# A change to a kernel

A Trainium2 kernel in raw Bass. Each change is traced through the code before it is run; then its result is given, and at the end why.

## The inputs

From the reference program:

~~~python
kernel_name = 'mk_macaron_d1_jaxref_r8_386d3d'
_drawn_inputs = setup_inputs
def setup_inputs(seed: int=0):
    np.random.seed(seed)
    _w = jnp.asarray
    def _L0_attn_setup():
        import jax, jax.numpy as jnp
        import numpy as np
        HEADS = 16
        DIM_HEADS = 64
        NUM_BUCKETS = 32
        MAX_DISTANCE = 128
        def _relative_position_bucket(rel_pos, num_buckets=NUM_BUCKETS, max_distance=MAX_DISTANCE):
            n = jnp.maximum(-rel_pos, 0)
            max_exact = num_buckets // 2
            is_small = n < max_exact
            nf = jnp.maximum(n, 1).astype(jnp.float32)
            val_if_large = max_exact + (jnp.log(nf / max_exact) / np.log(max_distance / max_exact) * (num_buckets - max_exact)).astype(jnp.int32)
            val_if_large = jnp.minimum(val_if_large, num_buckets - 1)
            return jnp.where(is_small, n, val_if_large)
        key = jax.random.key(seed)
        ks = jax.random.split(key, 6)
        B, N, D = (2, 256, 128)
        inner = HEADS * DIM_HEADS
        x = jax.random.normal(ks[0], (B, N, D), dtype=jnp.float32)
        Wq = jax.random.normal(ks[1], (D, inner), dtype=jnp.float32) * 0.02
        Wkv = jax.random.normal(ks[2], (D, 2 * DIM_HEADS), dtype=jnp.float32) * 0.02
        Wout = jax.random.normal(ks[3], (inner, D), dtype=jnp.float32) * 0.02
        bout = jnp.zeros((D,), dtype=jnp.float32)
        rel_emb = jax.random.normal(ks[4], (NUM_BUCKETS, HEADS), dtype=jnp.float32) * 0.02
        return {'x': x, 'Wq': Wq, 'Wkv': Wkv, 'Wout': Wout, 'bout': bout, 'rel_emb': rel_emb}
    _L0_attn_in = _L0_attn_setup()
    def _L0_ffn_setup():
        import jax, jax.numpy as jnp
        import numpy as np
        E = 8
        K = 2
        D = 128
        key = jax.random.key(seed)
        k0, k1, k2, k3 = jax.random.split(key, 4)
        x = jax.random.normal(k0, (2, 256, D), dtype=jnp.float32)
        gate_w = jax.random.normal(k1, (D, E), dtype=jnp.float32) * 0.02
        fc_w = jax.random.normal(k2, (E, D, 4 * D), dtype=jnp.float32) * 0.02
        proj_w = jax.random.normal(k3, (E, 4 * D, D), dtype=jnp.float32) * 0.02
        return {'x': x, 'gate_w': gate_w, 'fc_w': fc_w, 'proj_w': proj_w}
    _L0_ffn_in = _L0_ffn_setup()
    _d = {'L0_attn_x': _L0_attn_in['x'], 'L0_attn_Wq': _L0_attn_in['Wq'], 'L0_attn_Wkv': _L0_attn_in['Wkv'], 'L0_attn_Wout': _L0_attn_in['Wout'], 'L0_attn_bout': _L0_attn_in['bout'], 'L0_attn_rel_emb': _L0_attn_in['rel_emb'], 'L0_ffn_gate_w': _L0_ffn_in['gate_w'], 'L0_ffn_fc_w': _L0_ffn_in['fc_w'], 'L0_ffn_proj_w': _L0_ffn_in['proj_w']}
    _x0 = _d['L0_attn_x']
    _d['L0_attn_x'] = jax.random.normal(jax.random.fold_in(jax.random.key(seed), 1), (8, 512, 128), dtype=_x0.dtype)
    del _x0
    return _d
def setup_inputs(seed=0):
    import zlib
    import numpy as np
    out = dict(_drawn_inputs(seed))
    spreads = {'L0_attn_bout': (0.0, 0.1)}
    factors = {'L0_attn_Wq': 8.0, 'L0_attn_Wkv': 3.43, 'L0_attn_Wout': 3.478, 'L0_attn_rel_emb': 8.0}
    for name, (base, spread) in spreads.items():
        noise = np.random.default_rng([zlib.crc32(name.encode()), seed]).standard_normal(out[name].shape)
        drawn = base * np.exp(spread * noise) if base else spread * noise
        out[name] = jnp.asarray(drawn.astype(out[name].dtype))
    for name, factor in factors.items():
        out[name] = (out[name] * factor).astype(out[name].dtype)
    return out
~~~

## The kernel

This version passes the check below. Parts that the changes do not touch are left out, as marked.

~~~python
from contextlib import ExitStack
import math
import numpy as np
import concourse.bass as bass
from concourse import mybir
P = 128
D = 128
BATCH, SEQ = 8, 512
TILES = BATCH * SEQ // P
E, TOPK, F = 8, 2, 512
FC = F // P
ETILES = TILES * TOPK + E
PAIRS = TILES * TOPK
H, DH = 16, 64
HG, NG = 4, 4
QT = SEQ // P
BUCKETS, MAX_DISTANCE = 32, 128
RING = 8
EPS = 1e-5
ROWS = TILES * P
W = D + 2
NOWHERE = 1.0e5
GROUPS = [range(0, 8), range(8, 16), range(16, 24), range(24, 28), range(28, 30), range(30, 32)]
PIECES = [range(t, min(t + QT, group[-1] + 1)) for group in GROUPS for t in group[::QT]]
FILLS = 17
MASKED = -3.0e38
GROUP = QT * (QT + 1) // 2
PERIOD = NG * GROUP + 2
LEAD = 0.7
S_FIX = 1.1
HOP = {"same": 0.12, "other": 0.07, "pe": 0.22, "landing": 3.0}
# ... lines 32 to 35 left out
ALU = mybir.AluOpType
ACT = mybir.ActivationFunctionType
AX = mybir.AxisListType.X
ds = bass.ds
def bucket(n):
    exact = BUCKETS // 2
    if n < exact:
        return n
    large = exact + int(math.log(n / exact) / math.log(MAX_DISTANCE / exact) * (BUCKETS - exact))
    return min(large, BUCKETS - 1)
def bucket_runs():
    runs = []
    for n in range(SEQ):
        if runs and runs[-1][0] == bucket(n):
            runs[-1][2] = n + 1
        else:
            runs.append([bucket(n), n, n + 1])
    return runs
def build(nc, x, Wq, Wkv, Wout, bout, rel_emb, gate_w, fc_w, proj_w, out):
    ctx = ExitStack()
    with ctx:
        def sb(name, shape, dt=F32):
            return ctx.enter_context(nc.sbuf_tensor(name, shape, dt))
        def sem(name):
            return ctx.enter_context(nc.semaphore(name))
        xn_dram = nc.dram_tensor("xn_dram", [ROWS, D], F32).ap()
        slot_dram = nc.dram_tensor("slot_dram", [E * ROWS + P, W], F32).ap()
        y1_dram = nc.dram_tensor("y1_dram", [ETILES * P, D], F32).ap()
        y2_dram = nc.dram_tensor("y2_dram", [TILES * P * TOPK, D], F32).ap()
        ROW = SEQ + P
        bias_dram = nc.dram_tensor("bias_dram", [H, P, ROW], F32).ap()
        x_sb = sb("x_sb", [P, TILES, D])
        ident = sb("ident", [P, P])
        ones_bf = sb("ones_bf", [P, P], BF16)
        before = sb("before", [P, P], BF16)
# ... lines 71 to 75 left out
        gate_sb = sb("gate_sb", [P, E])
# ... lines 77 to 97 left out
        with ffn:
            def fb(name, shape, dt=F32):
                return ffn.enter_context(nc.sbuf_tensor(name, shape, dt))
# ... lines 101 to 146 left out
        with att:
            def ab(name, shape, dt=F32):
                return att.enter_context(nc.sbuf_tensor(name, shape, dt))
# ... lines 150 to 175 left out
        bank = [ctx.enter_context(nc.psum_tensor(f"bank{i}", [P, 512], F32)) for i in range(8)]
# ... lines 177 to 204 left out
        var2, ln2, xn2_done, xnT2_ps, xnT2_sb, logit2_ps, logit2_sb = (
            sem(n) for n in ("var2", "ln2", "xn2_done", "xnT2_ps", "xnT2_sb", "logit2_ps", "logit2_sb"))
        hot2_done, exp2_done, prefix2_ps, pos2_done = (sem(n) for n in ("hot2_done", "exp2_done", "prefix2_ps", "pos2_done"))
        base2_done = sem("base2_done")
        comb1, combined = sem("comb1"), sem("combined")
        weights_done, pool_comb, pool_combined = sem("weights_done"), sem("pool_comb"), sem("pool_combined")
        xa_done, misc_ps, misc_hi, misc_free, proj_ps, proj_done, s_ps, s_done, exp_done, rsum_done, norm_done = (
            sem(n) for n in ("xa_done", "misc_ps", "misc_hi", "misc_free", "proj_ps", "proj_done", "s_ps", "s_done", "exp_done",
                             "rsum_done", "norm_done"))
        pt_ps, pt_act, pt_dve, av_ps, bout_done, ot_done, v_done = (
            sem(n) for n in ("pt_ps", "pt_act", "pt_dve", "av_ps", "bout_done", "ot_done", "v_done"))
        block = ctx.enter_context(nc.Block())
        LAST = ETILES + 5
        def landed(r, k):
            return (r * ETILES // 4 + k // 4 + 1) * 16
        carriers = {}
        def apart(eng):
            eng.reg_alu(carriers[eng], carriers[eng], 1, op=ALU.bitwise_and)
        def carrier(eng):
            carriers[eng] = eng.alloc_register("carrier")
            eng.reg_mov(carriers[eng], 1)
        def carried(eng):
            eng.wait_ge(const_done, carriers[eng])
        def on(k, lag):
            return 0 <= k - lag < ETILES
        NU = NG * QT
        NB = NG * QT * (QT + 1) // 2
        BACK_BANK = [bank[5], bank[6]]
        FREE_BANKS = {"front": [bank[0], bank[1], bank[7]], "turned": [bank[2], bank[3], bank[4]]}
        def blk(n, jj):
            g, t = divmod(n, QT)
            return g * (QT * (QT + 1) // 2) + t * (t + 1) // 2 + jj
        def earlier(b, n, k):
            return (b, n - k) if n >= k else (b - 1, n - k + NU)
        def attention_tasks():
            tasks = {}
            def task(name, cost, needs, takes=None, frees=None):
                tasks[name] = (cost, needs, takes, frees)
            for b in range(BATCH):
                for q in range(QT):
                    task(("GA", b, q), {"pool": 2.6}, [("CB", b - 1, q // 2)])
                for z in range(2):
                    task(("CB", b, z), {"dve": 1.6}, [("GA", b, 2 * z), ("GA", b, 2 * z + 1)])
                task(("LS", b), {"dve": 2.6}, [("CB", b, 0), ("CB", b, 1), ("LN", b - 1)])
                task(("LA", b), {"act": 3.4}, [("LS", b)])
                task(("LN", b), {"dve": 2.0}, [("xT", b - 1), ("LA", b)])
                task(("BO", b), {"pool": 1.3}, [("LN", b)])
                task(("xT", b), {"pe": 0.45}, [("LN", b)], "front")
                task(("xTh", b), {"act": 0.48}, [("xT", b), ("Q", b - 2, NG - 1, 1), ("V", b - 2), ("K", b - 2)])
                task(("xTl", b), {"dve": 0.6}, [("xTh", b)], None, ("xT", b))
                task(("K", b), {"pe": 0.7}, [("xTl", b)], "front")
                task(("KH", b), {"act": 0.48}, [("K", b)] + [("S", b - 2, NU - 1, h) for h in range(HG)])
                task(("KL", b), {"dve": 0.6}, [("KH", b)], None, ("K", b))
                task(("V", b), {"pe": 1.1}, [("xTl", b)], "front")
                task(("VC", b), {"act": 0.3}, [("V", b), ("AV", b - 2, NU - 1)], None, ("V", b))
                for g in range(NG):
                    for c in range(2):
# ... lines 262 to 265 left out
                for n in range(NU):
                    g, t = divmod(n, QT)
                    for h in range(HG):
                        task(("S", b, n, h), {"pe": (0.24, 0.24, 0.34, 0.46)[t]},
                             [("KL", b), ("QL", b, g, h // 2), ("T", *earlier(b, n, 8), t)], "front")
                        task(("TTR", b, n, h), {"dve": (0.28, 0.41, 0.55, 0.68)[t]}, [("S", b, n, h), ("EXP", *earlier(b, n, 2), h)],
                             None, ("S", b, n, h))
                        task(("EXP", b, n, h), {"act": (0.385, 0.49, 0.6, 0.71)[t]}, [("TTR", b, n, h), ("R", *earlier(b, n, 8))])
                    task(("R", b, n), {"dve": 0.12}, [("EXP", b, n, h) for h in range(HG)] + [("N", *earlier(b, n, 8))])
                    task(("N", b, n), {"pool": (1.04, 1.9, 2.75, 3.6)[t]}, [("R", b, n)])
                    for jj in range(t + 1):
                        task(("T", b, n, jj), {"pe": 0.44}, [("N", b, n)], "turned")
                        task(("TC", b, n, jj), {"act": 0.48, "dve": 0.6}, [("T", b, n, jj), ("AV", *ring_user(b, n, jj))],
                             None, ("T", b, n, jj))
                    task(("AV", b, n), {"pe": 0.47 * (t + 1) + 0.2}, [("TC", b, n, jj) for jj in range(t + 1)] +
                         ([("VC", b)] if n == 0 else []) + [("YA", *earlier(b, n, 2))])
                    task(("O", b, n), {"act": 0.36}, [("AV", b, n), ("Y", *earlier(b, n, 2))])
                    task(("Y", b, n), {"pe": 0.45}, [("O", b, n)])
                    task(("YA", b, n), {"dve": 0.25}, [("Y", b, n), ("BO", b)])
                for q in range(QT):
                    task(("ST", b * QT + q), {"dve": 0.25}, [("YA", b, NU - QT + q)])
            for i, group in enumerate(GROUPS):
                task(("V2", i), {"dve": 1.7}, [("ST", t) for t in group])
                task(("A2", i), {"act": 3.4}, [("V2", i)])
                task(("I2", i), {"dve": 1.0}, [("A2", i)] + [("SC", t - 2 * QT) for t in group])
                for t in group:
                    task(("X2", t), {"dve": 0.34}, [("I2", i)])
                    task(("SC", t), {"pool": 2.6}, [("B2", i, 1)])
                mine = [m for m, piece in enumerate(PIECES) if piece[0] in group]
                for m in mine:
                    task(("T2", m), {"pe": 0.5}, [("X2", t) for t in PIECES[m]], "front")
                    task(("C2", m), {"act": 0.48}, [("T2", m), ("L2", m - 1)], None, ("T2", m))
                    task(("L2", m), {"pe": 0.6}, [("C2", m)], "front")
                    task(("G2", m), {"dve": 0.2}, [("L2", m), ("H2", i - 1, 1)], None, ("L2", m))
                task(("H2", i, 0), {"dve": 1.2}, [("G2", m) for m in mine] + [("B2", i - 1, 1), ("W3", i - 1)])
                task(("H2", i, 1), {"dve": 1.6}, [("H2", i, 0)])
                task(("W2", i), {"act": 0.25}, [("H2", i, 1)])
                task(("W3", i), {"dve": 0.6}, [("W2", i)])
                task(("P2", i), {"pe": 0.3}, [("H2", i, 1)], "front")
                task(("B2", i, 0), {"dve": 1.5}, [("P2", i)], None, ("P2", i))
                task(("B2", i, 1), {"dve": 1.2}, [("B2", i, 0)])
            return {k: (cost, [x for x in needs if x in tasks], takes, frees) for k, (cost, needs, takes, frees) in tasks.items()}
        def ring_user(b, n, jj):
            i = b * NB + blk(n, jj) - RING
            b2, i2 = divmod(i, NB)
            return (b2, [m for m in range(NU) if blk(m, m % QT) >= i2][0])
        def pre_at(group, kind):
            pace = 0.3 if group[-1] >= TILES - QT else 1.0
            b, t = divmod(group[-1], QT)
            return wanted_at(("YA", b, NU - QT + t)) + pace * {
                "ST": 0.0, "V2": 1.0, "A2": 1.1, "I2": 8.0, "X2": 15.0, "T2": 15.0, "C2": 15.1, "L2": 16.5, "G2": 16.6, "H2": 20.0, "P2": 21.1,
                "W2": 21.2, "W3": 24.0, "B2": 28.0, "SC": 36.0}[kind]
        def wanted_at(task):
            kind, b = task[0], task[1]
            at = b * PERIOD
            if kind in ("V2", "A2", "I2", "H2", "W2", "W3", "P2", "B2"):
                return pre_at(GROUPS[b], kind) + (task[2] if kind in ("H2", "B2") else 0)
            if kind in ("T2", "C2", "L2", "G2"):
                group = [group for group in GROUPS if PIECES[b][0] in group][0]
                return pre_at(group, kind) - (group[-1] - PIECES[b][-1])
            if kind in ("ST", "X2", "SC"):
                group = [group for group in GROUPS if b in group][0]
                return pre_at(group, kind) - (group[-1] - b)
            if kind in ("S", "TTR", "EXP", "R", "N"):
                g, t = divmod(task[2], QT)
                weight = [S_FIX + x + 1 for x in range(QT)]
                passed = sum(weight[:t]) + weight[t] * ((task[3] + 0.5) / HG if len(task) > 3 else 1.0)
                return at + (g - LEAD) * GROUP + GROUP * passed / sum(weight) + {"S": 0.0, "TTR": 0.2, "EXP": 0.4, "R": 0.5, "N": 0.6}[kind]
            if kind in ("T", "TC", "AV", "O", "Y", "YA"):
# ... lines 335 to 400 left out
        ORDER, BANK_OF, TAKEN_FROM = attention_order()
        def counted(engine, kinds, each=1):
            out, total = {}, 0
            for k in ORDER[engine]:
                if k[0] in kinds:
                    total += each(k) if callable(each) else each
                    out[k] = total
            return out
        MISC_PS, S_PS, PT_PS = counted("pe", ("xT", "K", "V", "Q")), counted("pe", ("S",)), counted("pe", ("T",))
        AV_PS, PROJ_PS = counted("pe", ("AV",)), counted("pe", ("Y",))
        MISC_HI = counted("act", ("xTh", "KH", "QH"), lambda k: 2 if k[0] == "QH" else 1)
        V_DONE, EXP_DONE, OT_DONE = counted("act", ("VC",)), counted("act", ("EXP",)), counted("act", ("O",))
        PT_ACT, PT_DVE = counted("act", ("TC",)), counted("dve", ("TC",))
        MISC_FREE, S_DONE, RSUM = counted("dve", ("xTl", "KL", "QL")), counted("dve", ("TTR",)), counted("dve", ("R",))
        XA_DONE, PROJ_DONE = counted("dve", ("LN",), QT), counted("dve", ("YA",))
        NORM, BOUT = counted("pool", ("N",)), counted("pool", ("BO",))
        YG_DONE = counted("dve", ("CB",), 2)
        XN2_DONE = counted("dve", ("X2",))
        XNT2_PS, XNT2_SB, LOGIT2_PS, LOGIT2_SB = counted("pe", ("T2",)), counted("act", ("C2",)), counted("pe", ("L2",)), counted("dve", ("G2",))
        def group_of(t):
            return [t in group for group in GROUPS].index(True)
        def half(t):
            return t // QT % 2
        def slots_of(tiles):
            return slice(tiles[0] % (2 * QT), tiles[-1] % (2 * QT) + 1)
        PLACE = {k: i for e in ORDER for i, k in enumerate(ORDER[e])}
        def freed(k):
            if k[0] == "TC":
                return (pt_act, PT_ACT[k]) if k in PT_ACT else (pt_dve, PT_DVE[k])
            if k[0] == "B2":
                return base2_done, k[1] + 1
            if k[0] == "C2":
                return xnT2_sb, XNT2_SB[k]
            if k[0] == "G2":
                return logit2_sb, LOGIT2_SB[k]
            return {"TTR": (s_done, S_DONE), "VC": (v_done, V_DONE)}.get(k[0], (misc_free, MISC_FREE))[0], \
                {"TTR": S_DONE, "VC": V_DONE}.get(k[0], MISC_FREE)[k]
        def in_order(first, second):
            assert first[1] < 0 or PLACE[first] < PLACE[second], (first, second)
        for e, kinds in (("dve", ("V2", "I2", "W3")), ("act", ("A2", "W2")), ("pe", ("P2",))):
            for kind in kinds:
                for i in range(1, len(GROUPS)):
                    in_order((kind, i - 1), (kind, i))
        for i in range(1, len(GROUPS)):
            in_order(("B2", i - 1, 1), ("H2", i, 0))
            in_order(("W3", i - 1), ("H2", i, 0))
            for m, piece in enumerate(PIECES):
                if piece[0] in GROUPS[i]:
                    in_order(("H2", i - 1, 1), ("G2", m))
            for t in GROUPS[i]:
                for t0 in GROUPS[i - 1]:
                    in_order(("SC", t0), ("SC", t))
        for k in ORDER["pe"]:
# ... lines 454 to 458 left out
            if k[0] == "K":
                for h in range(HG):
                    in_order(("S", k[1] - 2, NU - 1, h), k)
            if k[0] == "V":
# ... lines 463 to 471 left out
        def _(sp):
            xt = x.rearrange("b (t p) d -> p (b t) d", p=P)
            sp.dma_start(x_sb[:, 0:8, :], xt[:, 0:8, :]).then_inc(x_in[0], 16)
            sp.dma_start(gate_sb[:], gate_w).then_inc(small_in, 16)
            for i in range(1, 4):
                sp.dma_start(x_sb[:, 8 * i:8 * i + 8, :], xt[:, 8 * i:8 * i + 8, :]).then_inc(x_in[i], 16)
            sp.dma_start(w2_sb[:], proj_w.rearrange("e (c p) d -> p e c d", p=P)).then_inc(w2_in, 16)
            def bias_sp():
                sp.wait_ge(brow_done, 1)
                sp.dma_start(bias_dram, brow.unsqueeze(1).to_broadcast([H, P, ROW])).then_inc(brow_out, 16)
                sp.wait_ge(brow_out, 16)
                src = bass.AP(tensor=bias_dram.tensor, offset=bias_dram.offset + P - 1,
                              ap=[[ROW - 1, P], [P * ROW, H], [1, SEQ]])
                sp.dma_start(bias_tab[:], src).then_inc(bias_in, 16)
            expert_row = sp.alloc_register("expert_row")
            slot_row = sp.alloc_register("slot_row")
            def y1_out_sp(n):
                sp.wait_ge(yo_done, n + 1)
                sp.dma_start(y1_dram[n * P:(n + 1) * P, :], yo[:, n % 4, :]).then_inc(y1_out[n % 4], 16)
# ... lines 491 to 530 left out
            def fill_sp():
                rows = slot_dram.rearrange("(p r) w -> p r w", p=P)
                per = (E * ROWS + P) // P
                cuts = [per * i // FILLS for i in range(FILLS + 1)]
                for i, (r0, r1) in enumerate(zip(cuts, cuts[1:])):
                    if i == 0:
                        sp.wait_ge(early_const, 5)
                    sp.wait_ge(proj_done, 2 * i + 1)
                    sp.dma_start(rows[:, r0:r1, :], fill[:].unsqueeze(1).to_broadcast([P, r1 - r0, W])).then_inc(fill_done, 16)
            ffn_sp(0)
            fill_sp()
# ... lines 542 to 551 left out
        def _(gp):
            g = nc.gpsimd
            g.memset(ident[:], 0.0).then_inc(const_done, 1)
            g.memset(before[:], 1.0).then_inc(const_done, 1)
            g.memset(ones_bf[:], 1.0).then_inc(const_done, 1)
            gp.wait_ge(const_done, 3)
            g.affine_select(out=ident[:], in_=ident[:], compare_op=ALU.not_equal, fill=1.0,
# ... lines 559 to 578 left out
            for z in range(2):
                g.dma_start(wo_sb[z * DH:(z + 1) * DH, :, :, :].rearrange("p g c d -> p (g c) d"), wo_rows[z]).then_inc(wa_in, 16)
            g.dma_start(embT[:], rel_emb.rearrange("k h -> h k"), allow_slow_non_contiguous=True).then_inc(wa_in, 16)
            g.dma_start(bout_sb[:], bout.rearrange("(a d) -> a d", a=1).to_broadcast([P, D])).then_inc(wa_in, 16)
            gp.wait_ge(wa_in, 96)
            gp.wait_ge(split_hi, 4)
# ... lines 585 to 589 left out
            def first_lists_pool():
                for c in range(TOPK):
                    own = slice(c * TILES, (c + 1) * TILES)
                    gp.wait_ge(tiles_done, c + 1)
                    g.tensor_tensor(out=which[:, own, 1, :], in0=which[:, own, 0, :],
                                    in1=tile_val[:, own].unsqueeze(2).to_broadcast([P, TILES, ETILES]),
                                    op=ALU.mult).then_inc(pool_onehot, 1)
                gp.wait_ge(xn_out, 64)
                gp.wait_ge(route_done, 1)
            def ffn_pool(r):
                k0 = r * ETILES
                if r == 0:
                    first_lists_pool()
                for k in range(LAST):
                    if r == 0 and on(k, 0):
                        if k >= 4:
                            gp.wait_ge(xrT_ps, k - 3)
                        g.indirect_dma_start(out=xr[:, k % 4, 0:D], out_offset=None, in_=xn_dram,
                                             in_offset=bass.IndirectOffsetOnAxis(ap=gidx[:, k:k + 1], axis=0),
                                             ).then_inc(gathered[k % 4], 16)
                    if r and on(k, 5):
                        n = k - 5
                        gp.wait_ge(sidx_done, n + 1)
                        gp.wait_ge(yo_done, k0 + n + 1)
                        g.indirect_dma_start(out=y2_dram, in_=yo[:, n % 4, :], in_offset=None,
                                             out_offset=bass.IndirectOffsetOnAxis(ap=sidx[:, n:n + 1], axis=0),
                                             bounds_check=TILES * P * TOPK - 1, oob_is_err=False).then_inc(scattered[n % 4], 16)
                if r == 0:
                    for s in range(4):
                        gp.wait_ge(y1_out[s], 4 * ETILES)
                    return
                gp.wait_ge(weights_done, 1 + len(GROUPS))
                for i in range(TILES // 16):
                    own = slice(i * 16 + 12, i * 16 + 16)
                    gp.wait_ge(y2_in[3], (i + 1) * 16)
                    for c, w in ((0, gw1), (1, gw2)):
                        part = yc[:, 3, :, c * D:(c + 1) * D]
                        g.tensor_tensor(out=part, in0=part, in1=w[:, own].unsqueeze(2).to_broadcast([P, 4, D]),
                                        op=ALU.mult).then_inc(pool_comb, 1)
                    for c in range(TOPK):
                        gp.wait_ge(pool_comb, i * 3 + 2 + c)
                        g.tensor_tensor(out=x_sb[:, own, :], in0=x_sb[:, own, :], in1=yc[:, 3, :, c * D:(c + 1) * D],
                                        op=ALU.add).then_inc(pool_comb if c == 0 else pool_combined, 1)
            ffn_pool(0)
            def attention_pool():
                for k in ORDER["pool"]:
                    kind, b = k[0], k[1]
                    if kind == "GA":
                        q = k[2]
                        t = b * QT + q
                        if b >= 1:
                            gp.wait_ge(yg_done, YG_DONE["CB", b - 1, q // 2])
                        for c in range(TOPK):
                            g.indirect_dma_start(out=yg[:, q, c, :], out_offset=None, in_=y1_dram,
                                                 in_offset=bass.IndirectOffsetOnAxis(ap=pos_row[:, c * TILES + t:c * TILES + t + 1], axis=0),
                                                 ).then_inc(yg_in[q], 16)
                    elif kind == "BO":
                        gp.wait_ge(xa_done, XA_DONE["LN", b])
                        xb = x_sb[:, b * QT:(b + 1) * QT, :]
                        g.tensor_tensor(out=xb, in0=xb, in1=bout_sb[:].unsqueeze(1).to_broadcast([P, QT, D]),
                                        op=ALU.add).then_inc(bout_done, 1)
                    elif kind == "SC":
                        t = k[1]
                        gp.wait_ge(pos2_done, group_of(t) + 1)
                        gp.wait_ge(id_done, group_of(t) + 1)
                        if t == 0:
                            gp.wait_ge(fill_done, 16 * FILLS)
                        j = t % (2 * QT)
                        for c in range(TOPK):
                            g.indirect_dma_start(out=slot_dram, in_=slot[:, j, :], in_offset=None,
                                                 out_offset=bass.IndirectOffsetOnAxis(ap=idx2[:, c, j:j + 1], axis=0),
                                                 ).then_inc(slot_out[half(t)], 16)
                    elif kind == "N":
                        _, _, n = k
                        gp.wait_ge(rsum_done, RSUM["R", b, n])
                        pv = prob[n % 8][:]
                        g.tensor_tensor(out=pv, in0=pv, in1=rsum[:, n % 8, :].unsqueeze(2).to_broadcast([P, HG, (n % QT + 1) * P]),
                                        op=ALU.mult).then_inc(norm_done, 1)
            attention_pool()
            ffn_pool(1)
        @block.scalar
        def _(act):
            a = nc.scalar
            def ln_act(index, own):
                act.wait_ge(ln_var, index + 1)
                a.activation(lnt[:, 3, own], lnt[:, 2, own], ACT.Ln, bias=eps_t[:, 0:1]).then_inc(ln_ln, 1)
                act.wait_ge(ln_ln, 2 * index + 1)
                a.activation(lnt[:, 4, own], lnt[:, 3, own], ACT.Exp, scale=-0.5).then_inc(ln_ln, 1)
            def first_lists_act():
                act.wait_ge(const_done, 13)
                ln_act(0, slice(0, TILES))
                with act.Fori(0, TILES // 8) as i:
                    for u in range(2):
# ... lines 683 to 691 left out
            def ffn_act(r):
                if r == 0:
                    first_lists_act()
                k0 = r * ETILES
                for k in range(LAST):
                    if on(k, 3):
                        n = k - 3
                        act.wait_ge(up_ps, k0 + n + 1)
                        if n >= 2:
                            act.wait_ge(y_ps, k0 + n - 1)
                        a.activation(hT[:, n % 2, :], bank[2 + n % 2][:], ACT.Gelu).then_inc(gelu_done, 1)
            def attention_act():
                for k in ORDER["act"]:
# ... lines 705 to 713 left out
                    elif kind == "C2":
                        act.wait_ge(xnT2_ps, XNT2_PS["T2", b])
                        if ("L2", b - 1) in LOGIT2_PS:
                            act.wait_ge(logit2_ps, LOGIT2_PS["L2", b - 1])
                        w = len(PIECES[b]) * P
                        a.activation(xnT2[:, 0:w], BANK_OF["T2", b][:, 0:w], ACT.Copy).then_inc(xnT2_sb, 1)
                    elif kind == "W2":
                        js = slots_of(GROUPS[b])
                        act.wait_ge(hot2_done, b + 1)
                        a.activation(wt2[:, 1, js], wt2[:, 0, js], ACT.Exp).then_inc(exp2_done, 1)
                    elif kind == "xTh":
                        act.wait_ge(misc_ps, MISC_PS["xT", b])
                        a.activation(xTh[:, b % 2, :], BANK_OF["xT", b][:], ACT.Copy).then_inc(misc_hi, 1)
                    elif kind == "KH":
                        act.wait_ge(misc_ps, MISC_PS["K", b])
                        a.activation(kst[:, b % 2, 0, :], BANK_OF["K", b][:], ACT.Copy).then_inc(misc_hi, 1)
                    elif kind == "VC":
                        act.wait_ge(misc_ps, MISC_PS["V", b])
                        a.activation(vst[:, b % 2, :, :].rearrange("p t d -> p (t d)"), BANK_OF["V", b][:, 0:QT * DH], ACT.Copy).then_inc(v_done, 1)
                    elif kind == "QH":
                        _, _, g, c = k
# ... lines 735 to 744 left out
                    elif kind == "TC":
                        _, _, n, jj = k
                        act.wait_ge(pt_ps, PT_PS["T", b, n, jj])
                        if b * NB + blk(n, jj) >= RING:
                            act.wait_ge(av_ps, AV_PS[("AV", *ring_user(b, n, jj))])
                        a.activation(pT[:, (b * NB + blk(n, jj)) % RING, :], BANK_OF["T", b, n, jj][:], ACT.Copy).then_inc(pt_act, 1)
                    elif kind == "O":
                        _, _, n = k
                        act.wait_ge(av_ps, AV_PS["AV", b, n])
                        if b * NU + n >= 2:
                            act.wait_ge(proj_ps, PROJ_PS[("Y", *earlier(b, n, 2))])
                        a.activation(ot[:, n % 2, :], BACK_BANK[n % 2][:, 0:2 * P], ACT.Copy).then_inc(ot_done, 1)
            ffn_act(0)
            attention_act()
            ffn_act(1)
        @block.vector
        def _(dve):
            v = nc.vector
            carrier(dve)
            def step_done(ins):
                vstep[0] += 1
                ins.then_inc(dstep, 1)
                dve.wait_ge(dstep, vstep[0])
            def async_done(ins):
                vstep[0] += 1
                ins.then_inc(dstep, 1)
            def waited():
                dve.wait_ge(dstep, vstep[0])
            def tile_stats(t):
                v.bn_stats(out=stats[:, ds(t, 1), :].rearrange("p a s -> p (a s)"),
                           in_=x_sb[:, ds(t, 1), :].rearrange("p a d -> p (a d)")).then_inc(dstep, 1)
            def statistics(tiles):
                for t in tiles:
                    tile_stats(t)
                vstep[0] += len(tiles)
            def variance(done, index, own):
# ... lines 781 to 789 left out
                step_done(v.tensor_tensor(lnt[:, 5, own], lnt[:, 5, own], lnt[:, 3, own], ALU.add))
                v.tensor_scalar(lnt[:, 2, own], lnt[:, 5, own], 1.0 / D, None, ALU.mult).then_inc(done, 1)
                dve.wait_ge(done, index + 1)
            def inverse_deviation(done, index, own):
                dve.wait_ge(done, 2 * index + 2)
                y = lnt[:, 4, own]
                step_done(v.tensor_tensor(lnt[:, 0, own], y, y, ALU.mult))
                step_done(v.scalar_tensor_tensor(out=lnt[:, 1, own], in0=lnt[:, 2, own], scalar=EPS, in1=lnt[:, 0, own],
                                                 op0=ALU.add, op1=ALU.mult))
                step_done(v.tensor_scalar(lnt[:, 0, own], lnt[:, 1, own], -0.5, 1.5, ALU.mult, ALU.add))
                step_done(v.tensor_tensor(rstd[:, own], y, lnt[:, 0, own], ALU.mult))
            def bias_row():
                dve.wait_ge(wa_in, 96)
                async_done(v.memset(brow[:, SEQ:], MASKED))
                for k, n0, n1 in bucket_runs():
                    async_done(v.tensor_scalar(brow[:, SEQ - n1:SEQ - n0], embT[:, k:k + 1].to_broadcast([H, n1 - n0]),
                                               DH ** 0.5, None, ALU.mult))
                waited()
                v.engine_nop().then_inc(brow_done, 1)
            def first_lists():
# ... lines 810 to 888 left out
                step_done(v.tensor_copy(gidx[:], invt[:, 1, :]))
                v.tensor_scalar(gidx[:], gidx[:], 1, None, ALU.logical_shift_right).then_inc(route_done, 1)
                dve.wait_ge(route_done, 1)
            def second_lists():
# ... lines 893 to 968 left out
            def attention_dve():
                for k in ORDER["dve"]:
                    kind, b = k[0], k[1]
                    own = slice(b * QT, (b + 1) * QT)
                    if kind in ("V2", "I2", "H2", "W3", "B2"):
                        group = GROUPS[b]
                        nt = len(group)
                        own = slice(group[0], group[-1] + 1)
                        js = slots_of(group)
                    if kind == "V2":
                        variance(var2, b, own)
                    elif kind == "I2":
                        inverse_deviation(ln2, b, own)
                        if b:
                            for z in {half(t) for t in group}:
                                dve.wait_ge(slot_out[z], 16 * TOPK * QT * (max(t for t in group if half(t) == z) // (2 * QT)))
                        v.tensor_copy(slot[:, js, D:D + 1].rearrange("p t a -> p (t a)"), id_row[:, own]).then_inc(id_done, 1)
                    elif kind == "X2":
                        t = b
                        v.tensor_scalar(slot[:, t % (2 * QT), 0:D], x_sb[:, t, :], mean[:, t:t + 1], rstd[:, t:t + 1],
                                        ALU.subtract, ALU.mult).then_inc(xn2_done, 1)
                    elif kind == "G2":
                        dve.wait_ge(logit2_ps, LOGIT2_PS["L2", b])
                        ins = v.tensor_copy(lga[:, slots_of(PIECES[b]), :].rearrange("p t e -> p (t e)"), BANK_OF["L2", b][:, 0:len(PIECES[b]) * E])
                        ins.then_inc(logit2_sb, 1)
                    elif kind == "H2":
                        c = k[2]
                        if c == 0:
                            dve.wait_ge(logit2_sb, max(LOGIT2_SB["G2", m] for m, piece in enumerate(PIECES) if piece[0] in group))
                        bc = lambda x: x.unsqueeze(2).to_broadcast([P, nt, E])
                        rev = rev8[:].unsqueeze(1).to_broadcast([P, nt, E])
                        src = (lga, lgb)[c]
                        best = slot[:, js, D + 1] if c == 0 else top2[:, 2, js]
                        step_done(v.tensor_reduce(out=top2[:, c, js], in_=src[:, js, :], op=ALU.max, axis=AX))
                        step_done(v.tensor_tensor(eqa[:, js, :], src[:, js, :], bc(top2[:, c, js]), ALU.is_equal))
                        step_done(v.tensor_tensor(eqa[:, js, :], eqa[:, js, :], rev, ALU.mult))
                        step_done(v.tensor_reduce(out=best, in_=eqa[:, js, :], op=ALU.max, axis=AX))
                        step_done(v.tensor_tensor(hot2[:, c, js, :], rev, bc(best), ALU.is_equal))
                        if c == 0:
                            step_done(v.scalar_tensor_tensor(out=lgb[:, js, :], in0=hot2[:, 0, js, :], scalar=MASKED, in1=lga[:, js, :],
                                                             op0=ALU.mult, op1=ALU.add))
                        else:
                            async_done(v.tensor_tensor(wt2[:, 0, js], top2[:, 1, js], top2[:, 0, js], ALU.subtract))
                            step_done(v.tensor_tensor(hot2b[:, js, :], hot2[:, 0, js, :], hot2[:, 1, js, :], ALU.add))
                            v.engine_nop().then_inc(hot2_done, 1)
                    elif kind == "W3":
                        dve.wait_ge(exp2_done, b + 1)
                        step_done(v.tensor_scalar(wt2[:, 2, js], wt2[:, 1, js], 2.0, 2.0, ALU.mult, ALU.add))
                        step_done(v.reciprocal(gw1[:, own], wt2[:, 2, js]))
                        v.tensor_tensor(gw2[:, own], gw1[:, own], wt2[:, 1, js], ALU.mult).then_inc(weights_done, 1)
                    elif kind == "B2":
                        sums = BANK_OF["P2", b]
                        tot = sums[:, 0:nt * E].rearrange("p (t e) -> p t e", e=E)
                        pre = sums[:, 2 * QT * E:(2 * QT + nt) * E].rearrange("p (t e) -> p t e", e=E)
                        if k[2] == 0:
                            dve.wait_ge(prefix2_ps, b + 1)
                            async_done(v.memset(scan2[:, :, 0:4, :], 0.0))
                            async_done(v.tensor_copy(scan2[:, 0, 4, :], run[:]))
                            step_done(v.tensor_copy(scan2[:, 0, 5:4 + nt, :], tot[:, 0:nt - 1, :]))
                            cur = 0
                            for sh in [x for x in (1, 2, 4) if x < nt]:
                                step_done(v.tensor_tensor(scan2[:, 1 - cur, 4:4 + nt, :], scan2[:, cur, 4:4 + nt, :],
                                                          scan2[:, cur, 4 - sh:4 + nt - sh, :], ALU.add))
                                cur = 1 - cur
                            async_done(v.tensor_tensor(run[:], scan2[:, cur, 3 + nt, :], tot[:, nt - 1, :], ALU.add))
                            step_done(v.tensor_tensor(lgb[:, js, :], scan2[:, cur, 4:4 + nt, :], pre, ALU.add))
                            v.engine_nop().then_inc(base2_done, 1)
                        else:
                            for c in range(TOPK):
# ... lines 1038 to 1065 left out
                    elif kind == "xTl":
                        dve.wait_ge(misc_hi, MISC_HI["xTh", b])
                        v.tensor_tensor(xTl[:, b % 2, :], BANK_OF["xT", b][:], xTh[:, b % 2, :].bitcast(F32), ALU.subtract).then_inc(misc_free, 1)
                    elif kind == "KL":
                        dve.wait_ge(misc_hi, MISC_HI["KH", b])
# ... lines 1071 to 1088 left out
                        v.tensor_tensor_reduce(out=prob[n % 8][:, h, :], in0=BANK_OF["S", b, n, h][:, 0:w],
                                               in1=bias_tab[:, HG * (n // QT) + h, SEQ - w:SEQ], scale=-1.0, scalar=3.4e38,
                                               op0=ALU.add, op1=ALU.min,
                                               accum_out=negmax[:, i % 8:i % 8 + 1]).then_inc(s_done, 1)
                    elif kind == "R":
                        _, _, n = k
                        dve.wait_ge(exp_done, max(EXP_DONE["EXP", b, n, h] for h in range(HG)))
                        v.reciprocal(rsum[:, n % 8, :], lsum[:, n % 8, :]).then_inc(rsum_done, 1)
                    elif kind == "TC":
                        _, _, n, jj = k
                        dve.wait_ge(pt_ps, PT_PS["T", b, n, jj])
                        if b * NB + blk(n, jj) >= RING:
                            dve.wait_ge(av_ps, AV_PS[("AV", *ring_user(b, n, jj))])
                        v.tensor_copy(pT[:, (b * NB + blk(n, jj)) % RING, :], BANK_OF["T", b, n, jj][:]).then_inc(pt_dve, 1)
                    elif kind == "YA":
                        _, _, n = k
                        dve.wait_ge(proj_ps, PROJ_PS["Y", b, n])
                        if n < QT:
                            dve.wait_ge(bout_done, BOUT["BO", b])
                        else:
                            dve.wait_ge(proj_done, PROJ_DONE["YA", b, n - QT])
                        xt = x_sb[:, b * QT + n % QT, :]
                        v.tensor_tensor(xt, xt, BACK_BANK[n % 2][:, 2 * P:2 * P + D], ALU.add).then_inc(proj_done, 1)
                    elif kind == "ST":
                        dve.wait_ge(proj_done, PROJ_DONE["YA", b // QT, NU - QT + b % QT])
# ... lines 1114 to 1121 left out
        def _(pe):
            t_ = nc.tensor
            pe.wait_ge(const_done, 13)
            pe.wait_ge(small_in, 16)
            def three(dst, hi, lo, mh, ml, first=True, last=True):
                t_.matmul(dst, hi, mh, start=first, stop=False)
                t_.matmul(dst, hi, ml, start=False, stop=False)
                return t_.matmul(dst, lo, mh, start=False, stop=last)
            expert = [pe.alloc_register(f"expert{i}") for i in range(4)]
            def expert_of(s):
                return pe.snap(expert[s % 4], min_val=0, max_val=E - 1)
            def first_lists_pe():
                def transposes(gi, u):
                    pe.wait_ge(xn_done, gi * 4 + 4)
                    for q in range(4):
                        ins = t_.transpose(bank[u][:, q * P:(q + 1) * P], xn[:, gi * 4 + q, :], ident[:])
                    ins.then_inc(xnT_ps, 1)
                def logits(gi, u):
                    pe.wait_ge(xnT_sb, gi + 1)
                    for q in range(4):
                        t_.matmul(bank[2][:, (gi * 4 + q) * E:(gi * 4 + q + 1) * E], xngT[:, u, q * P:(q + 1) * P], gate_sb[:],
                                  start=True, stop=True).then_inc(logit_ps, 1)
                groups = TILES // 4
                for gi in range(groups + 1):
# ... lines 1146 to 1151 left out
                t_.matmul(bank[3][:, 0:TILES * E], ones_bf[:], hot, start=True, stop=True)
                t_.matmul(bank[4][:, 0:TILES * E], before[:], hot, start=True, stop=True).then_inc(prefix_ps, 1)
                for c in range(PAIRS):
                    if c % TILES == 0:
# ... lines 1156 to 1159 left out
            def ffn_pe(r):
# ... lines 1161 to 1166 left out
                for k in range(LAST):
                    if on(k, 2):
# ... lines 1169 to 1171 left out
                        if n >= 2:
                            pe.wait_ge(xrT_done, k0 + n - 1)
                        t_.transpose(bank[n % 2][:, 0:P], xr[:, n % 4, 0:D], ident[:]).then_inc(xrT_ps, 1)
                    if on(k, 3):
                        n = k - 3
# ... lines 1177 to 1184 left out
                    if on(k, 4):
# ... lines 1186 to 1190 left out
                        for c in range(FC):
                            ins = t_.matmul(bank[6 + n % 2][:, 0:D], hT[:, n % 2, c * P:(c + 1) * P],
                                            w2_sb[:, ds(e, 1), c, :].rearrange("p a d -> p (a d)"),
                                            start=(c == 0), stop=(c == FC - 1))
                        ins.then_inc(y_ps, 1)
            def attention_pe():
                for k in ORDER["pe"]:
                    kind, b = k[0], k[1]
                    if k in BANK_OF:
                        out = BANK_OF[k]
                        if TAKEN_FROM[k]:
                            pe.wait_ge(*freed(TAKEN_FROM[k]))
                    if kind == "T2":
                        pe.wait_ge(xn2_done, max(XN2_DONE["X2", t] for t in PIECES[b]))
                        for q, t in enumerate(PIECES[b]):
                            ins = t_.transpose(out[:, q * P:(q + 1) * P], slot[:, t % (2 * QT), 0:D], ident[:])
                        ins.then_inc(xnT2_ps, 1)
                    elif kind == "L2":
                        pe.wait_ge(xnT2_sb, XNT2_SB["C2", b])
                        for q in range(len(PIECES[b])):
                            ins = t_.matmul(out[:, q * E:(q + 1) * E], xnT2[:, q * P:(q + 1) * P], gate_sb[:], start=True, stop=True)
                        ins.then_inc(logit2_ps, 1)
                    elif kind == "P2":
                        nt = len(GROUPS[b])
                        pe.wait_ge(hot2_done, b + 1)
                        hot = hot2b[:, slots_of(GROUPS[b]), :].rearrange("p t e -> p (t e)")
                        t_.matmul(out[:, 0:nt * E], ones_bf[:], hot, start=True, stop=True)
                        t_.matmul(out[:, 2 * QT * E:(2 * QT + nt) * E], before[:], hot, start=True, stop=True).then_inc(prefix2_ps, 1)
                    elif kind == "xT":
                        pe.wait_ge(xa_done, XA_DONE["LN", b])
                        for q in range(QT):
                            ins = t_.transpose(out[:, q * P:(q + 1) * P], xa[:, q, :], ident[:])
                        ins.then_inc(misc_ps, 1)
                    elif kind == "K":
                        pe.wait_ge(misc_free, MISC_FREE["xTl", b])
                        three(out[:], wks[:, 0, :], wks[:, 1, :], xTh[:, b % 2, :], xTl[:, b % 2, :]).then_inc(misc_ps, 1)
                    elif kind == "V":
                        pe.wait_ge(misc_free, MISC_FREE["xTl", b])
                        for q in range(QT):
                            c = slice(q * P, (q + 1) * P)
                            ins = three(out[:, q * DH:(q + 1) * DH], xTh[:, b % 2, c], xTl[:, b % 2, c], wvs[:, 0, :], wvs[:, 1, :])
                        ins.then_inc(misc_ps, 1)
                    elif kind == "Q":
# ... lines 1234 to 1237 left out
                    elif kind == "S":
# ... lines 1239 to 1246 left out
                        t_.matmul(out[:, 0:w], q, kst[:, b % 2, 0, 0:w], start=True, stop=False)
                        t_.matmul(out[:, 0:w], q, kst[:, b % 2, 1, 0:w], start=False, stop=True).then_inc(s_ps, 1)
                    elif kind == "T":
                        _, _, n, jj = k
                        if jj == 0:
                            pe.wait_ge(norm_done, NORM["N", b, n])
                        for h in range(HG):
                            ins = t_.transpose(out[:, h * P:(h + 1) * P], prob[n % 8][:, h, jj * P:(jj + 1) * P], ident[:])
# ... lines 1255 to 1283 left out
_INS = ["L0_attn_x", "L0_attn_Wq", "L0_attn_Wkv", "L0_attn_Wout", "L0_attn_bout", "L0_attn_rel_emb",
        "L0_ffn_gate_w", "L0_ffn_fc_w", "L0_ffn_proj_w"]
def kernel(**inputs):
# ... lines 1287 to 1290 left out
    for name in _INS:
        a = np.ascontiguousarray(inputs[name])
        arrays[name] = a
        args.append(nc.dram_tensor(name, a.shape, mybir.dt.from_np(a.dtype), kind="ExternalInput").ap())
    args.append(nc.dram_tensor("out", (BATCH, SEQ, D), F32, kind="ExternalOutput").ap())
# ... lines 1296 to 1299 left out
~~~

## The check

Each version is built for the chip and then run in the instruction-level simulator with its race detector on. The run must end, and the outputs must be finite and agree with the reference within bounds. A version can fail by a data race, a semaphore race, a deadlock, NaN or inf, wrong values, a read of memory that it has not written, or a refusal by the build. The simulator fills memory that was never written with NaN and refuses most reads of bytes that still belong to an earlier tile. The race detector takes semaphore waits and drains, with what follows from them, as order. Queue order serves between TensorE's matmuls and transposes, except in the row-tile case below; on another engine it does not order a compute instruction's write after an earlier compute instruction's read, whatever the distance. It also counts as data races, when nothing orders them, two engines on one PSUM bank and 32-partition quadrant, reads included; two matmuls from different row tiles of one tiling mode into one bank and quadrant; and two Pool instructions in which different Q7 cores both read or both write the same 16 partitions, the cores being counted from each operand's start partition. A wait on an engine's compute instruction covers its earlier compute instructions. Most reads of SBUF or PSUM bytes last written under another tensor's name are refused, padding included.

## Change 1, to the kernel above

~~~diff
--- before.py
+++ after.py
@@ -230,6 +230,7 @@
         NU = NG * QT
         NB = NG * QT * (QT + 1) // 2
         BACK_BANK = [bank[5], bank[6]]
+        LOGIT2_BANK, PREFIX2_BANK = (x[:, 3 * P:4 * P] for x in BACK_BANK)
         FREE_BANKS = {"front": [bank[0], bank[1], bank[7]], "turned": [bank[2], bank[3], bank[4]]}
         def blk(n, jj):
             g, t = divmod(n, QT)
@@ -295,14 +296,14 @@
                 for m in mine:
                     task(("T2", m), {"pe": 0.5}, [("X2", t) for t in PIECES[m]], "front")
                     task(("C2", m), {"act": 0.48}, [("T2", m), ("L2", m - 1)], None, ("T2", m))
-                    task(("L2", m), {"pe": 0.6}, [("C2", m)], "front")
-                    task(("G2", m), {"dve": 0.2}, [("L2", m), ("H2", i - 1, 1)], None, ("L2", m))
+                    task(("L2", m), {"pe": 0.6}, [("C2", m), ("G2", m - 1)])
+                    task(("G2", m), {"dve": 0.2}, [("L2", m), ("H2", i - 1, 1)])
                 task(("H2", i, 0), {"dve": 1.2}, [("G2", m) for m in mine] + [("B2", i - 1, 1), ("W3", i - 1)])
                 task(("H2", i, 1), {"dve": 1.6}, [("H2", i, 0)])
                 task(("W2", i), {"act": 0.25}, [("H2", i, 1)])
                 task(("W3", i), {"dve": 0.6}, [("W2", i)])
-                task(("P2", i), {"pe": 0.3}, [("H2", i, 1)], "front")
-                task(("B2", i, 0), {"dve": 1.5}, [("P2", i)], None, ("P2", i))
+                task(("P2", i), {"pe": 0.3}, [("H2", i, 1), ("B2", i - 1, 0)])
+                task(("B2", i, 0), {"dve": 1.5}, [("P2", i)])
                 task(("B2", i, 1), {"dve": 1.2}, [("B2", i, 0)])
             return {k: (cost, [x for x in needs if x in tasks], takes, frees) for k, (cost, needs, takes, frees) in tasks.items()}
         def ring_user(b, n, jj):
@@ -427,12 +428,8 @@
         def freed(k):
             if k[0] == "TC":
                 return (pt_act, PT_ACT[k]) if k in PT_ACT else (pt_dve, PT_DVE[k])
-            if k[0] == "B2":
-                return base2_done, k[1] + 1
             if k[0] == "C2":
                 return xnT2_sb, XNT2_SB[k]
-            if k[0] == "G2":
-                return logit2_sb, LOGIT2_SB[k]
             return {"TTR": (s_done, S_DONE), "VC": (v_done, V_DONE)}.get(k[0], (misc_free, MISC_FREE))[0], \
                 {"TTR": S_DONE, "VC": V_DONE}.get(k[0], MISC_FREE)[k]
         def in_order(first, second):
@@ -989,7 +986,7 @@
                                         ALU.subtract, ALU.mult).then_inc(xn2_done, 1)
                     elif kind == "G2":
                         dve.wait_ge(logit2_ps, LOGIT2_PS["L2", b])
-                        ins = v.tensor_copy(lga[:, slots_of(PIECES[b]), :].rearrange("p t e -> p (t e)"), BANK_OF["L2", b][:, 0:len(PIECES[b]) * E])
+                        ins = v.tensor_copy(lga[:, slots_of(PIECES[b]), :].rearrange("p t e -> p (t e)"), LOGIT2_BANK[:, 0:len(PIECES[b]) * E])
                         ins.then_inc(logit2_sb, 1)
                     elif kind == "H2":
                         c = k[2]
@@ -1017,7 +1014,7 @@
                         step_done(v.reciprocal(gw1[:, own], wt2[:, 2, js]))
                         v.tensor_tensor(gw2[:, own], gw1[:, own], wt2[:, 1, js], ALU.mult).then_inc(weights_done, 1)
                     elif kind == "B2":
-                        sums = BANK_OF["P2", b]
+                        sums = PREFIX2_BANK
                         tot = sums[:, 0:nt * E].rearrange("p (t e) -> p t e", e=E)
                         pre = sums[:, 2 * QT * E:(2 * QT + nt) * E].rearrange("p (t e) -> p t e", e=E)
                         if k[2] == 0:
@@ -1207,15 +1204,19 @@
                         ins.then_inc(xnT2_ps, 1)
                     elif kind == "L2":
                         pe.wait_ge(xnT2_sb, XNT2_SB["C2", b])
+                        if b:
+                            pe.wait_ge(logit2_sb, LOGIT2_SB["G2", b - 1])
                         for q in range(len(PIECES[b])):
-                            ins = t_.matmul(out[:, q * E:(q + 1) * E], xnT2[:, q * P:(q + 1) * P], gate_sb[:], start=True, stop=True)
+                            ins = t_.matmul(LOGIT2_BANK[:, q * E:(q + 1) * E], xnT2[:, q * P:(q + 1) * P], gate_sb[:], start=True, stop=True)
                         ins.then_inc(logit2_ps, 1)
                     elif kind == "P2":
                         nt = len(GROUPS[b])
                         pe.wait_ge(hot2_done, b + 1)
+                        if b:
+                            pe.wait_ge(base2_done, b)
                         hot = hot2b[:, slots_of(GROUPS[b]), :].rearrange("p t e -> p (t e)")
-                        t_.matmul(out[:, 0:nt * E], ones_bf[:], hot, start=True, stop=True)
-                        t_.matmul(out[:, 2 * QT * E:(2 * QT + nt) * E], before[:], hot, start=True, stop=True).then_inc(prefix2_ps, 1)
+                        t_.matmul(PREFIX2_BANK[:, 0:nt * E], ones_bf[:], hot, start=True, stop=True)
+                        t_.matmul(PREFIX2_BANK[:, 2 * QT * E:(2 * QT + nt) * E], before[:], hot, start=True, stop=True).then_inc(prefix2_ps, 1)
                     elif kind == "xT":
                         pe.wait_ge(xa_done, XA_DONE["LN", b])
                         for q in range(QT):
~~~

### Trace

1. The diff, hunk by hunk.
 - New names: `LOGIT2_BANK` is columns 384:512 of bank[5], and `PREFIX2_BANK` is columns 384:512 of bank[6].
 - `attention_tasks`: L2 and P2 no longer take a "front" bank, and G2 and (B2, i, 0) no longer free one. L2 now needs (G2, m-1); P2 needs (B2, i-1, 0).
 - `freed`: the B2 and G2 branches go (`base2_done`, `logit2_sb`).
 - G2 on DVE reads `LOGIT2_BANK` instead of `BANK_OF["L2", b]`.
 - B2 on DVE reads `PREFIX2_BANK`.
 - L2 on PE adds a wait on `logit2_sb` for b > 0 and writes `LOGIT2_BANK`. P2 adds a wait on `base2_done` for b > 0 and writes `PREFIX2_BANK`.

2. Shapes. A piece has at most QT = 4 tiles, so L2 writes 4 * 8 = 32 columns, bank[5] columns 384:416. P2 has nt at most 8. Its totals go to slice columns 0:64 and its prefixes start at 2*QT*E = 64, ending at 128, so they fill bank[6] columns 384:512 exactly. AV/O use 0:2*P = 0:256 and Y/YA use 2*P:2*P+D = 256:384. No byte overlap arises, and each matmul stays inside one 2 KiB bank.

3. Can the names be missing at run time? `out` in `attention_pe` is set only when `k in BANK_OF`, and L2 and P2 no longer read it. G2 and B2 no longer index `BANK_OF`. The generator expression in the new line binds its own `x`, so the DRAM argument `x` survives. `attention_order` is left out and its handling of a task with `takes` None is not visible, but tasks such as AV and Y already have that form.

4. Are the new waits reachable? There are 9 pieces (2+2+2+1+1+1) and 6 groups. L2 piece 1 waits for `LOGIT2_SB["G2", 0]` = 1, and piece 8 waits for G2 of piece 7, 8 if G2 runs in piece order. The task graph lists (G2, m-1) before (L2, m), so the schedule places it earlier. P2 group 1 waits `base2_done` >= 1, raised by `v.engine_nop().then_inc(base2_done, 1)` in (B2, 0, 0); group 5 waits for 5. (B2, i-1, 0) is a listed need. No cycle is seen: G2 m-1 needs L2 m-1 and the previous group's H2, none of which needs L2 m.

5. Removed blocks in `freed`. They served front banks handed on from G2 or B2. With `frees` gone from those tasks, `TAKEN_FROM` should no longer name them, so the fallback on `MISC_FREE` should not meet such a key. Reuse of the two new slices by their own users is covered: L2 b waits for G2 b-1, and P2 b waits for base2 of b-1, which B2 raises after its last read of `tot` and `pre`.

6. Accumulation bits. Every L2 and P2 matmul has `start=True`, and the Trainium skill's PSUM page says this clears the bits of the whole 2 KiB bank on the written quadrants. Could that break an open AV or Y sum? PE issues task by task, so L2 lands between tasks and not inside one. The AV and Y matmul lines are left out. If each task closes its own groups, completed data stays intact because only bits are cleared. Nothing printed shows damage here.

7. The other tenants of bank[5]. For even n the cycle is: AV(n) on PE writes 0:256; O(n) on ACT reads `BACK_BANK[n % 2][:, 0:2 * P]`; Y(n) on PE writes 256:384; YA(n) on DVE reads `BACK_BANK[n % 2][:, 2 * P:2 * P + D]`. The tasks AV(n+2) needs include YA(n), so this cycle keeps one engine in the bank at a time. Bank[6] does the same for odd n. Does anything place L2 or P2 in this cycle? The needs of (L2, m) are C2 m and G2 m-1; those of (P2, i) are H2 and B2 i-1. Neither names O, Y or YA. No AV or Y need names G2 or B2.

8. Does disjointness of columns help? No. The PSUM page says that accesses of two engines to one bank and 32-partition quadrant collide even at disjoint columns, and that guarding must be by bank and quadrant. L2, AV, O, Y, YA and G2 reach the same partition quadrants of bank[5] in different columns. The check counts such a pair as a data race.

9. Write side, by hand. Group 0 ends at tile 7, whose YA is (YA, 1, 15). `pre_at` puts L2 16.5 after that, inside batch 2, where the AV/O/Y/YA cycle of 16 values of n runs through banks 5 and 6.
 - Piece 0: PE waits only for `xnT2_sb` = 1, an ACT instruction. That covers ACT instructions ahead of C2.
 - If an even AV(n) was issued just before and O(n) sits after C2 on ACT, O reads bank[5] while L2 writes it.
 - If instead Y(n) was just issued, YA(n) on DVE reads bank[5]. The C2 wait says nothing about that YA.
 - Other PE waits (TTR counts, norm_done) may cover it by chance of placement; none is there for this purpose.

10. Read side. After L2 piece 0, DVE runs G2, reading bank[5] 384:416. PE goes on. If its next bank[5] writer is Y(n), that task's listed need is O(n), raised by ACT. If it is AV(n+2), its needs are YA(n) and TC counts, and YA(n) can precede G2 on DVE, which covers nothing of G2. PE then writes bank[5] while G2 reads it. The only waits aimed at G2 are at L2 of the next piece and at H2.

11. Bank[6] likewise. P2 writes after `hot2_done`, a DVE instruction, so YA reads ahead of H2 are covered, but O(n) of odd n on ACT need not be. B2 then reads `tot` and `pre` over a long chain: copy, up to three scan steps, the `run` add and the `lgb` add, task cost 1.5. PE moves through odd AV and Y with no wait on `base2_done`. A GROUP is about 10 units for four n, so a bank[6] writer comes about every 5 units, and a read window of 1.5 units recurs for 6 groups. `run` depends on `tot` late in the chain, so the window is real.

12. Could the schedule save all of them? `attention_order` and parts of `wanted_at` are left out, so exact positions are not known. Nine L2/G2 pairs and six P2/B2 pairs must each avoid the ACT and DVE readers before and the PE writers after. Only the last groups (28-30, 30-32) run partly where attention has thinned. Earlier groups sit in steady batches. All fifteen being covered by accident is improbable.

13. Weighing. Shapes, names and waits close in steps 2 to 5, and no deadlock appears. Values would probably come out right byte-wise. The open item is the pair G2 or B2 reading bank[5] or bank[6] against AV/Y writes, and L2/P2 writes against O/YA reads, unordered in the printed needs and waits. The forecast is that the race detector reports a PSUM bank conflict before any wrong value matters.

Verdict before the run: it fails with a data race (chance of passing: 6 in 100).

### Result

The version failed with a data race.

~~~text
PsumBankConflict: PSUM bank conflict (core 0): Activation READ(bank5) and the earlier PE WRITE(bank5) both use PSUM bank 5, partitions 0-31, and nothing orders them: the earlier instruction is PE instruction #1855 and engine Activation is only synchronized with PE instructions through #1849.
Prior Instruction I-17129 :  PE Matmult out=[dt.float32@bank5_set+408:[[512, 128], [1, 8]]] in=[dt.float32@gate_sb_set:[[8, 128], [1, 8]], dt.float32@xnT2_set+384:[[512, 128], [1, 128]]] start_tensor_calc=True stop_tensor_calc=True tile_size=(128, 128) tile_position=(0, 0)  update:S[logit2_ps]++1
Current Instruction I-4621 : ACT Activation wait:S[proj_ps]>=35 out=[dt.float32@ot_set:[[512, 128], [1, 256]]] in=[dt.float32@bank5_set:[[512, 128], [1, 256]], 0, 1, 0] func=ActivationFunctionType.Copy  update:S[ot_done]++1
~~~

## Trying a fix

Step 9 found it, first bullet: L2's q = 3 matmul (bank5+408, PE #1855) is unordered against O's bank5 read, ACT being synchronized only through #1849. A repair must seat L2/G2 and P2/B2 between one YA and the next same-parity AV, in tasks and waits.

~~~diff
--- before.py
+++ after.py
@@ -238,6 +238,22 @@
         def earlier(b, n, k):
             return (b, n - k) if n >= k else (b - 1, n - k + NU)
+        def back_turns():
+            follows, held = {}, {}
+            for i, group in enumerate(GROUPS):
+                b, t = divmod(group[-1], QT)
+                first = b * NU + NU - QT + t + 1
+                uses = [(("L2", m), ("G2", m), 0) for m, piece in enumerate(PIECES) if piece[0] in group]
+                for use, read, side in uses + [(("P2", i), ("B2", i, 0), 1)]:
+                    follows[use] = ("YA", BATCH - 1, NU - 2 + side)
+                    for u in range(first, BATCH * NU):
+                        av = ("AV", *divmod(u, NU))
+                        if u % 2 == side and wanted_at(av) >= wanted_at(read):
+                            follows[use] = ("YA", *earlier(av[1], av[2], 2))
+                            held.setdefault(av, []).append(read)
+                            break
+            return follows, held
         def attention_tasks():
             tasks = {}
+            follows, held = back_turns()
             def task(name, cost, needs, takes=None, frees=None):
                 tasks[name] = (cost, needs, takes, frees)
@@ -280,5 +296,5 @@
                              None, ("T", b, n, jj))
                     task(("AV", b, n), {"pe": 0.47 * (t + 1) + 0.2}, [("TC", b, n, jj) for jj in range(t + 1)] +
-                         ([("VC", b)] if n == 0 else []) + [("YA", *earlier(b, n, 2))])
+                         ([("VC", b)] if n == 0 else []) + [("YA", *earlier(b, n, 2))] + held.get(("AV", b, n), []))
                     task(("O", b, n), {"act": 0.36}, [("AV", b, n), ("Y", *earlier(b, n, 2))])
                     task(("Y", b, n), {"pe": 0.45}, [("O", b, n)])
@@ -297,5 +313,5 @@
                     task(("T2", m), {"pe": 0.5}, [("X2", t) for t in PIECES[m]], "front")
                     task(("C2", m), {"act": 0.48}, [("T2", m), ("L2", m - 1)], None, ("T2", m))
-                    task(("L2", m), {"pe": 0.6}, [("C2", m), ("G2", m - 1)])
+                    task(("L2", m), {"pe": 0.6}, [("C2", m), ("G2", m - 1), follows["L2", m]])
                     task(("G2", m), {"dve": 0.2}, [("L2", m), ("H2", i - 1, 1)])
                 task(("H2", i, 0), {"dve": 1.2}, [("G2", m) for m in mine] + [("B2", i - 1, 1), ("W3", i - 1)])
@@ -303,5 +319,5 @@
                 task(("W2", i), {"act": 0.25}, [("H2", i, 1)])
                 task(("W3", i), {"dve": 0.6}, [("W2", i)])
-                task(("P2", i), {"pe": 0.3}, [("H2", i, 1), ("B2", i - 1, 0)])
+                task(("P2", i), {"pe": 0.3}, [("H2", i, 1), ("B2", i - 1, 0), follows["P2", i]])
                 task(("B2", i, 0), {"dve": 1.5}, [("P2", i)])
                 task(("B2", i, 1), {"dve": 1.2}, [("B2", i, 0)])
@@ -401,4 +417,5 @@
             return order, {k: x[2] for k, x in at_bank.items()}, taken_from
         ORDER, BANK_OF, TAKEN_FROM = attention_order()
+        FOLLOWS, HELD = back_turns()
         def counted(engine, kinds, each=1):
             out, total = {}, 0
@@ -1198,4 +1215,11 @@
                         if TAKEN_FROM[k]:
                             pe.wait_ge(*freed(TAKEN_FROM[k]))
+                    if k in FOLLOWS:
+                        pe.wait_ge(proj_done, PROJ_DONE[FOLLOWS[k]])
+                    for read in HELD.get(k, ()):
+                        if read[0] == "G2":
+                            pe.wait_ge(logit2_sb, LOGIT2_SB[read])
+                        else:
+                            pe.wait_ge(base2_done, read[1] + 1)
                     if kind == "T2":
                         pe.wait_ge(xn2_done, max(XN2_DONE["X2", t] for t in PIECES[b]))
~~~

L2 and P2 now wait for the YA that ends a turn of their bank, and the next AV there waits for G2 or B2, so O, YA, G2 and B2 are ordered through PE on both sides. The new needs of AV follow the order of wanted times, so a cycle is unlikely. The risk lies in the left-out scheduler: a moved schedule could fail an `in_order` assertion or uncover an order that another wait only gave by chance. Chance of passing: 77 in 100.

The patched version passed the check.

The pass confirms that L2/G2 and P2/B2 in fixed gaps of banks 5 and 6 leave no reported conflict; the patched version was not run on a chip. It is a cure and keeps the spare columns, giving up earlier gaps; the next AV's overlap with G2 or B2, which it removes, was itself a conflict under the check. That wanted times avoid a cycle was a guess at left-out lines. "must seat" is too strong: a gap between O and Y would also do. The reported case is the second bullet of step 9, not the first, which holds only the C2 wait. The P2/B2 half was not tested alone.

## Why change 1 failed

The deciding rule, from the check and the Trainium skill's PSUM page, is that accesses of two engines to one bank and quadrant need an order, even in disjoint columns. Before the change, L2 and P2 took "front" banks, outside banks 5 and 6, and waited through `freed` for the previous user. On a chip, an overlap raises `PSUM_COLLISION` and mostly gives the reader wrong data, by the same page; the chip case was not run.

The trace in hindsight. The forecast was right. Steps 7 and 8 decided it, and the first case of step 9 is the reported one.
Step 11 is false in "a bank[6] writer comes about every 5 units": AV and Y of each odd n both write bank[6], so two come in about 5 units. It also sets a task cost of 1.5 beside units of wanted time, and nothing printed makes the two the same unit: the PE costs of S, T, AV and Y for four n come to 16.82, against a `GROUP` of 10.
The 16.5 of step 9 holds for piece 1; for piece 0 `wanted_at` takes off 4, which leaves 12.5.
Steps 11 and 12 also count one group too many: (ST, 31) needs (YA, 7, 15), the last attention step, so the L2/G2 and P2/B2 work of tiles 30 and 31 runs wholly after the attention accesses to banks 5 and 6. That leaves at most five groups exposed, with at most eight L2/G2 pairs and five P2/B2 pairs, and not six groups and fifteen pairs.
Steps 3, 4, 5 and 12 leaned on the left-out `attention_order`; step 6 rested on left-out AV and Y matmuls.
The first run settles that the schedule does not cover L2 against O. Whether the G2 and P2/B2 conflicts of steps 10 and 11 would have been reported stays open, since that run stopped at the first conflict; the patched version, which still uses both banks, orders these pairs as well.

To carry over. When a matmul output moves into spare columns of a PSUM bank that another chain already uses, check the new write and its later read against every access that the chain makes from a different engine to the same quadrants. Waits must order each such pair, one way or the other, since the rule goes by bank and quadrant and not by column.
